# A change to a kernel

A Trainium2 kernel in raw Bass. Each change is traced through the code before it is run; then its result is given, and at the end why.

## The inputs

From the reference program:

~~~python
kernel_name = 'mk_pixart_seq_d4_seqx_r8_919e9a'
~~~

The reference program's inputs, by name, type and shape:

~~~text
x: float32 [8, 256, 128]
cond_1024: float32 [8, 128]
ctx_768: float32 [8, 1601, 96]
L0_xcond_ln1_w: float32 [128]
L0_xcond_ln1_b: float32 [128]
L0_xcond_g1_w: float32 [128, 128]
L0_xcond_g1_b: float32 [128]
L0_xcond_b1_w: float32 [128, 128]
L0_xcond_b1_b: float32 [128]
L0_xcond_ln2_w: float32 [128]
L0_xcond_ln2_b: float32 [128]
L0_xcond_g2_w: float32 [128, 128]
L0_xcond_g2_b: float32 [128]
L0_xcond_b2_w: float32 [128, 128]
L0_xcond_b2_b: float32 [128]
L0_xcond_sa_wq: float32 [128, 1024]
L0_xcond_sa_wkv: float32 [128, 2048]
L0_xcond_sa_wo: float32 [1024, 128]
L0_xcond_sa_bo: float32 [128]
L0_xcond_ca_lnc_w: float32 [96]
L0_xcond_ca_lnc_b: float32 [96]
L0_xcond_ca_wq: float32 [128, 1024]
L0_xcond_ca_wkv: float32 [96, 2048]
L0_xcond_ca_wo: float32 [1024, 128]
L0_xcond_ca_bo: float32 [128]
L0_xcond_ff_w1: float32 [128, 512]
L0_xcond_ff_b1: float32 [512]
L0_xcond_ff_w2: float32 [512, 128]
L0_xcond_ff_b2: float32 [128]
L1_xcond_W_ada: float32 [128, 768]
L1_xcond_b_ada: float32 [768]
L1_xcond_W_qkv: float32 [128, 384]
L1_xcond_b_qkv: float32 [384]
L1_xcond_W_proj: float32 [128, 128]
L1_xcond_b_proj: float32 [128]
L1_xcond_W_ctx: float32 [96, 128]
L1_xcond_b_ctx: float32 [128]
L1_xcond_W_q: float32 [128, 128]
L1_xcond_W_k: float32 [128, 128]
L1_xcond_W_v: float32 [128, 128]
L1_xcond_W_out: float32 [128, 128]
L1_xcond_b_out: float32 [128]
L1_xcond_W_fc1: float32 [128, 512]
L1_xcond_b_fc1: float32 [512]
L1_xcond_W_fc2: float32 [512, 128]
L1_xcond_b_fc2: float32 [128]
L2_xcond_n1_w: float32 [128, 256]
L2_xcond_n1_b: float32 [256]
L2_xcond_n2_w: float32 [128, 256]
L2_xcond_n2_b: float32 [256]
L2_xcond_n3_w: float32 [128, 256]
L2_xcond_n3_b: float32 [256]
L2_xcond_q1: float32 [128, 1024]
L2_xcond_k1: float32 [128, 1024]
L2_xcond_v1: float32 [128, 1024]
L2_xcond_o1_w: float32 [1024, 128]
L2_xcond_o1_b: float32 [128]
L2_xcond_q2: float32 [128, 1024]
L2_xcond_k2: float32 [96, 1024]
L2_xcond_v2: float32 [96, 1024]
L2_xcond_o2_w: float32 [1024, 128]
L2_xcond_o2_b: float32 [128]
L2_xcond_ff_w1: float32 [128, 1024]
L2_xcond_ff_b1: float32 [1024]
L2_xcond_ff_w2: float32 [512, 128]
L2_xcond_ff_b2: float32 [128]
L3_xcond_adaln_w: float32 [1152, 128]
L3_xcond_adaln_b: float32 [1152]
L3_xcond_qn_w: float32 [8]
L3_xcond_qn_b: float32 [8]
L3_xcond_kn_w: float32 [8]
L3_xcond_kn_b: float32 [8]
L3_xcond_ca_in_w: float32 [384, 128]
L3_xcond_ca_in_b: float32 [384]
L3_xcond_ca_out_w: float32 [128, 128]
L3_xcond_ca_out_b: float32 [128]
L3_xcond_cond_w: float32 [128, 96]
L3_xcond_cond_b: float32 [128]
L3_xcond_w1: float32 [512, 128]
L3_xcond_w3: float32 [512, 128]
L3_xcond_w2: float32 [128, 512]
~~~

## The kernel

This version passes the check below. Parts that the changes do not touch are left out, as marked.

~~~python
from contextlib import ExitStack
from dataclasses import dataclass
import concourse.bass as bass
from concourse import mybir
F32 = mybir.dt.float32
BF16 = mybir.dt.bfloat16
F16 = mybir.dt.float16
ALU = mybir.AluOpType
ACT = mybir.ActivationFunctionType
AX = mybir.AxisListType
P = 128
B, N, D = 8, 256, 128
M, DC = 1601, 96
H = 16
QT = N // P
CT = -(-M // P)
LAST = M - (CT - 1) * P
MP = CT * P
FF = 4
BANK = 512
RING, SLOTS, PROBS = 3, 2, 4
NK_SLOTS, QM_SLOTS, VS_SLOTS = 3, 2, 4
EPS0, EPS1 = 1e-5, 1e-6
class Attention:
    def __init__(self, sub, wide, cross, rope=False, src=None, time=0.0):
        self.sub, self.wide, self.cross, self.rope, self.src, self.time = sub, wide, cross, rope, src, time
        self.heads = 2 if wide else 4
        self.units = H // self.heads
        self.keys = M if cross else N
        self.kt = -(-self.keys // P)
        self.pairs = -(-self.kt // 2)
        self.halves = 1 if wide else 2
        self.chunks = self.pairs * self.halves
        self.scale = float((64 if wide else 8) ** -0.5)
# ... lines 35 to 37 left out
        self.kc = [(a, b - a) for a, b in zip(cuts, cuts[1:])]
        self.ops = 1 + len(self.kc)
        per = 4 if cross or not wide else 2
        self.vjobs = [(t, min(per, self.kt - t)) for t in range(0, self.kt, per)]
        self.jobs = self.wide_jobs() if wide else self.narrow_jobs()
        kinds = [kind for kind, _, _ in self.jobs]
        self.shift_job = kinds.index("shift")
# ... lines 45 to 55 left out
        end = [("sum", 0, 0)]
# ... lines 57 to 72 left out
    def tiles(self, pair):
        return range(2 * pair, min(2 * pair + 2, self.kt))
    def adds(self, pair):
        return 1 + 2 * pair - (pair == self.pairs - 1 and self.kt % 2)
WIDE = {0: Attention(0, True, False, rope=True, time=8.0), 1: Attention(1, True, True, rope=True, time=28.0),
        6: Attention(6, True, False, time=7.0), 7: Attention(7, True, True, time=26.0)}
NARROW = {3: Attention(3, False, False, time=6.0), 4: Attention(4, False, True, src=0, time=21.0),
          9: Attention(9, False, False, time=6.0), 10: Attention(10, False, True, src=1, time=21.0)}
ATT = {**WIDE, **NARROW}
FFN = {2: 0, 5: 1, 8: 2, 11: 3}
END = 12
NARROW_AT = {s: i for i, s in enumerate(NARROW)}
ATTS = [ATT[s] for s in sorted(ATT)]
BEFORE = {s: ATTS[i - 1] for i, s in enumerate([*sorted(ATT), END]) if i}
# ... lines 87 to 90 left out
    t, before = ATT.get(s), BEFORE[s]
# ... lines 92 to 115 left out
def takes_bank(kind):
    return kind not in QUIET
# ... lines 118 to 127 left out
    out, chunk, wide_at, narrow_at = [], 0, 0, 0
# ... lines 129 to 136 left out
UNITS, N_CHUNKS = make_units()
CHUNKS = [(un, c) for un in UNITS for c in range(un.t.chunks)]
AFTER = {"load": 1.5, "stats": 4.5, "ln": 1.2, "ctx": 1.0, "gate": 1.0, "src": 1.2, "keys": 1.0, "val": 1.2, "turn": 1.2,
         "back": 1.2, "project": 1.5, "ff": 0.2, "ffout": 1.5, "hn": 2.0, "queries": 1.2}
LEAD = {"op": (-2, 0.30), "low": (-2, 0.90), "max": (-1, 0.20), "shift": (-1, 0.28), "val": (0, 0.24)}
CLASS = {"op": "op", "low": "op", "max": "max", "shift": "shift", "val": "val", "sum": "sum"}
def make_order():
    out = []
    begins, ends, expanded, values_at, scores_at, scored, done = {}, {}, {}, {}, {}, {}, {}
# ... lines 146 to 150 left out
        at = free
# ... lines 152 to 154 left out
        order = sorted(early) + [m for m in range(len(prelude(s))) if m not in early]
# ... lines 156 to 188 left out
        first, value = scores_at[n], values_at[n, 0]
# ... lines 190 to 227 left out
        for j, kind in enumerate(kinds):
# ... lines 229 to 247 left out
    for un in UNITS:
# ... lines 249 to 254 left out
        for pair in range(t.pairs):
            values_at[n, pair] = clock + (pair + 0.6) * t.time / t.pairs
            put(values_at[n, pair], "values", n, pair)
        put(values_at[n, t.pairs - 1] + 0.0005, "close", n)
        clock += t.time
        place_scores(un)
        place_jobs(un)
# ... lines 262 to 292 stand in the diff
NQ, NK, NO, NV = 0, 4 * P, 8 * P, 12 * P
NCOLS = 12 * P + 4 * 32
# ... lines 295 to 329 left out
    def __init__(self, sem, steps, credit=0):
        self.sem, self.credit, self.base, self.total = sem, credit, {}, 0
        for key, n in steps:
            self.base[key] = self.total
            self.total += n
    def at(self, b, key, c=0):
        return b * self.total + (self.base[key] + c + self.credit)
    def ago(self, b, key, c=0):
        return b * self.total + (self.base[key] + c + self.credit - self.total)
def build(nc, a):
    with ExitStack() as ctx:
        def sb(name, shape, dt=F32):
            return ctx.enter_context(nc.sbuf_tensor(name, shape, dt))
        def psum(name, shape):
            return ctx.enter_context(nc.psum_tensor(name, shape, F32))
        def sem(name):
            return ctx.enter_context(nc.semaphore(name))
# ... lines 347 to 374 left out
        stats = sb("stats", [P, QT, 6])
# ... lines 376 to 379 left out
        h_t = sb("h_t", [D, 2, N])
        hn_sum = sb("hn_sum", [P, 32])
        hn_var = sb("hn_var", [P, 32])
        hn_rstd = sb("hn_rstd", [P, 32])
# ... lines 384 to 420 left out
        hn = ff_h_flat[:, 0:N].rearrange("p (h d) -> p h d", d=8)
        hn_cen = ff_g_flat[:, 0:N].rearrange("p (h d) -> p h d", d=8)
# ... lines 423 to 425 left out
        scores = psum("scores", [P, 2 * SLOTS, BANK])
# ... lines 427 to 437 left out
        def kinds_of(kind, n=1):
# ... lines 439 to 487 left out
        hn_step = per_prelude("hn_step", lambda s, u: 5 * (s == 9))
        hn_rstd_ready = per_prelude("hn_rstd_ready", lambda s, u: 2 * (s == 9))
# ... lines 490 to 508 left out
        def taken(b, one):
            r = slot_free[bank(one)]
            return r.sem, r.at(b, "pass", RING_AT[one][2] + 1)
        def full(b, one):
            return job_full.sem, job_full.at(b, "pass", RING_AT[one][0] + 1)
        def latest(ones):
            return {bank(one): one for one in sorted(ones, key=RING_AT.get)}.values()
        def item_of(s, u, kind, j=0):
# ... lines 517 to 521 left out
        def after_of(s):
            order = [*sorted(ATT), END]
# ... lines 524 to 528 left out
        def keys_from(t, u):
            if not t.cross:
                return (n_t if t.sub == 9 else h_t)[:, u, :]
            if t.src is not None or t.sub == 1:
                return src_t[:, u, :]
            return ctx_t[:, u, :]
        def kop_of(un):
# ... lines 536 to 543 stand in the diff
            return (x_nv if un.t.cross else nv_few)[:, un.u, :, :]
        def split_of(s, u, kind):
            if kind == "queries":
                return q_split[:, u, :, :]
            return x_nk if ATT[s].cross else k_few[:, u, :, :]
# ... lines 549 to 556 left out
        def reuse_attn(engine, b, un):
            if un.n == 0:
                return
            old = UNITS[un.n - 1]
# ... lines 561 to 570 left out
        def _(sp):
# ... lines 572 to 610 left out
            wides = [un for un in UNITS if un.t.wide]
            firsts = [un for un in wides if un.p == 0]
            def one_pass(b, more):
# ... lines 614 to 621 stand in the diff
                            if j == un.t.last_op:
                                wait(full(b, one))
                                load_weights(follows)
                            if j == un.t.last_val:
                                wait(full(b, one))
                                load_value_weights(follows)
                    elif one[0] == "copy":
# ... lines 629 to 631 left out
                        for h in range(2):
                            part = slice(64 * h, 64 * h + 64)
                            sp.dma_start(cop[part, h, 0:un.t.keys], kop[part, h, 0:un.t.keys]).then_inc(c_in[z].sem, 16)
# ... lines 635 to 707 left out
        def _(pool):
# ... lines 709 to 728 left out
            def program(b):
# ... lines 730 to 759 left out
                def add_weights(un, pair):
# ... lines 761 to 767 left out
                    for k in t.tiles(pair):
# ... lines 769 to 773 left out
                        before = probs[0:rows_, g % PROBS, 0:BANK] if k == 1 else total
                        if k > 1:
                            pool.wait_ge(weight_step.sem, weight_step.at(b, n, done))
# ... lines 777 to 779 left out
                def divide(un):
                    pool.wait_ge(*taken(b, ("job", un.n, un.t.sum_job)))
# ... lines 782 to 784 left out
                def mask_queries(un):
                    z = un.narrow_at % NK_SLOTS
                    pool.wait_ge(nq_in[z].sem, nq_in[z].at(b, un.n, 48))
                    if un.narrow_at >= QM_SLOTS:
                        old = narrow_before(un, QM_SLOTS)
                        pool.wait_ge(scores_full.sem, scores_full.at(b, old.n, old.t.chunks))
# ... lines 791 to 804 stand in the diff
        @block.tensor
        def _(pe):
# ... lines 807 to 817 left out
            def program(b):
                def stored(s, u, m):
                    pe.wait_ge(*taken(b, ("pre", s, u, m)))
                def pre(one):
# ... lines 822 to 932 left out
                def wide_job(one):
                    un, j = UNITS[one[1]], one[2]
                    t, u, n, z = un.t, un.u, un.n, un.n % 2
                    kind, i, k = t.jobs[j]
                    if not takes_bank(kind):
                        return
                    src = keys_from(t, u)
                    w_at = un.wide_at % 2
                    if j == 0:
                        if un.p == 0:
                            stored(t.sub, u, len(prelude(t.sub)) - 1)
                        pe.wait_ge(stage_in[w_at].sem, stage_in[w_at].at(b, n, 48 if t.rope else 32))
                    if kind == "max":
                        pe.wait_ge(*taken(b, ("job", n, op_job(t, k + 1))))
                    if kind == "shift":
                        pe.wait_ge(max_ready.sem, max_ready.at(b, n, 1))
                    if kind == "val" and i == 0:
                        pe.wait_ge(v_in[w_at].sem, v_in[w_at].at(b, n, 16))
                    if kind == "sum":
                        pe.wait_ge(weight_step.sem, weight_step.at(b, n, t.adds(t.pairs - 1)))
# ... lines 953 to 957 left out
                    elif kind == "op":
                        a0, w = t.kc[i - 1]
# ... lines 960 to 979 left out
                def narrow_job(one):
                    un, j = UNITS[one[1]], one[2]
                    t, n, z = un.t, un.n, un.narrow_at % NK_SLOTS
                    kind, i, k = t.jobs[j]
                    if j == 0:
                        pe.wait_ge(nk_in[z].sem, nk_in[z].at(b, n, 48))
                        pe.sem_inc(waited_pe, 1)
                        pe.wait_ge(masked.sem, masked.at(b, n, 1))
                    if kind == "shift":
                        pe.wait_ge(max_ready.sem, max_ready.at(b, n, 1))
                    free, value = room(one)
                    pe.wait_ge(free, value(b))
                    out = ring[:, bank(one), :]
                    if kind == "shift":
                        for q in range(QT):
                            last = mm(out[0:32, q * P:(q + 1) * P], max_cols[:, q, :], ident, True, True)
                    else:
                        h, q = i
                        a0, w = t.kc[k]
                        for m, qq in enumerate(range(QT) if q is None else [q]):
                            last = mm(out[:, m * w:(m + 1) * w], qm[:, un.narrow_at % QM_SLOTS, h, qq * P:(qq + 1) * P],
                                      nk[:, z, a0:a0 + w], True, True)
                    last.then_inc(job_full.sem, 1)
# ... lines 1003 to 1026 left out
                def weigh_values(n, pair):
                    un = UNITS[n]
                    t = un.t
                    if pair == 0:
# ... lines 1031 to 1038 left out
                        old, ago = unit_before(n, 1)
                        pe.wait_ge(o_copied.sem, (o_copied.ago if ago else o_copied.at)(b, old.n, 1))
                    pe.wait_ge(exp_done.sem, exp_done.at(b, n, (pair + 1) * t.halves))
                    v = values_of(un)
                    for k in t.tiles(pair):
                        r, at = t.rows(k), k % 2
                        for h in range(t.heads):
                            g = un.chunk + pair * t.halves + h // 2
                            slot = g % PROBS
# ... lines 1048 to 1050 left out
                            else:
                                c0 = NINE * (4 * un.p + h)
# ... lines 1053 to 1066 stand in the diff
        @block.scalar
        def _(act):
# ... lines 1069 to 1073 left out
            def copy(out, src, **kw):
                return act.activation(out, src, ACT.Identity, **kw)
            def program(b):
# ... lines 1077 to 1165 left out
                def shift_queries(one):
                    un = UNITS[one[1]]
                    if un.t.jobs[one[2]][0] != "shift":
                        return
                    act.wait_ge(*full(b, one))
                    for h in range(4):
                        last = copy(qm[0:32, un.narrow_at % QM_SLOTS, h, :], ring[0:32, bank(one), 0:N], scale=head_part[0:32, h:h + 1])
                    last.then_inc(*release(one))
                def exps(g):
# ... lines 1175 to 1178 left out
                    old, co, ago = chunk_before(g, PROBS)
                    act.wait_ge(av_done.sem, (av_done.ago if ago else av_done.at)(b, old.n, co // old.t.halves + 1))
                    if old.t.wide:
                        act.wait_ge(weight_step.sem, (weight_step.ago if ago else weight_step.at)(b, old.n, old.t.adds(co)))
# ... lines 1183 to 1190 left out
                    act.activation(to, src, ACT.Exp, scale=t.scale).then_inc(exp_done.sem, 1)
                def close(n):
                    un = UNITS[n]
                    if un.p == 0:
# ... lines 1195 to 1210 stand in the diff
        @block.vector
        def _(dve):
            for r in range(RING):
# ... lines 1214 to 1240 left out
            def program(b):
# ... lines 1242 to 1260 left out
                def norm(one):
                    _, s, u, m = one
                    n = norms_before(s, m) + 1
                    if s == 0:
                        dve.wait_ge(x_done.sem, x_done.at(b, (s, u), 1))
                    else:
                        done = [i for i, (k, _, _) in enumerate(prelude(s)[:m]) if k in ("project", "ffout")]
                        dve.wait_ge(*taken(b, ("pre", s, u, done[-1])))
                    dve.sem_inc(waited_dve, 1)
                    for q in range(QT):
                        last = dve.bn_stats(stats[:, q, :], x[:, u, q, :])
                    last.then_inc(stat.sem, 1)
                    dve.wait_ge(stat.sem, stat.at(b, (s, u), n))
                    dve.sem_inc(waited_dve, 1)
                    for q in range(QT):
                        last = dve.bn_aggr(mv[:, q, :], stats[:, q, :])
                    last.then_inc(mv_ready.sem, 1)
# ... lines 1278 to 1293 left out
                def context(one, j):
                    _, s, u, m = one
                    if j == 0:
                        dve.wait_ge(ctx_in_done.sem, ctx_in_done.at(b, (s, u), 32))
                        dve.sem_inc(waited_dve, 1)
                        for t, n in tiles:
                            last = dve.bn_stats(ctx_stats[0:n, t, :], ctx_in[0:n, t, :])
                        last.then_inc(ctx_stat.sem, 1)
                        dve.wait_ge(ctx_stat.sem, ctx_stat.at(b, (s, u), 1))
                        dve.sem_inc(waited_dve, 1)
                        for t, n in tiles:
                            last = dve.bn_aggr(ctx_mv[0:n, t, :], ctx_stats[0:n, t, :])
                        last.then_inc(ctx_mv_ready.sem, 1)
                    elif j == 4:
                        dve.wait_ge(ctx_mv_ready.sem, ctx_mv_ready.at(b, (s, u), 1))
                        dve.wait_ge(ctx_rstd_ready.sem, ctx_rstd_ready.at(b, (s, u), 1))
                        dve.wait_ge(*full(b, ("pre", s, u, m - 1)))
                        for t, n in tiles:
                            rows_ = ctx_in[0:n, t, :]
# ... lines 1313 to 1319 stand in the diff
                        for g in range(4):
                            part = slice(32 * g, 32 * g + 32)
                            last = dve.tensor_copy(narrow_b[part, 0:2, :], bias_in[part, :, g:16:4])
                        last.then_inc(bias_ready.sem, 1)
                    dve.wait_ge(ab_ready.sem, ab_ready.at(b, (0, 0), 1))
# ... lines 1325 to 1330 stand in the diff
                def headnorm(one, j):
                    _, s, u, m = one
                    def step(n):
# ... lines 1334 to 1339 stand in the diff
                        dve.tensor_copy(n_t[:, u, :], ring[:, r, 0:N]).then_inc(*release(one))
                        return
                    dve.tensor_copy(hn[:, :, :], ring[:, r, 0:N].rearrange("p (h d) -> p h d", d=8)).then_inc(*release(one))
                    dve.wait_ge(*taken(b, one))
                    dve.tensor_reduce(hn_sum[:, :], hn[:, :, :], AX.X, ALU.add).then_inc(hn_step.sem, 1)
                    step(1)
                    dve.scalar_tensor_tensor(hn_cen[:, :, :], spread_(hn_sum), -1.0 / 8, hn[:, :, :], ALU.mult, ALU.add)\
                        .then_inc(hn_step.sem, 1)
                    step(2)
                    dve.scalar_tensor_tensor(hn_sq[:, :, :], hn_cen[:, :, :], 1.0 / 8, hn_cen[:, :, :], ALU.mult, ALU.mult)\
# ... lines 1350 to 1357 stand in the diff
                        return
                    dve.wait_ge(*full(b, one))
                    dve.wait_ge(*taken(b, ("pre", s, u, m - 1)))
                    for n in range(2):
                        c = j - 1 + n
                        col = C_FFB + FFN[sub] * 8 + FF + c
# ... lines 1364 to 1366 left out
                def ff_output(one, sub):
                    _, s, u, m = one
# ... lines 1369 to 1377 left out
                def low_half(one, kind, j):
                    _, s, u, m = one
                    a0, w = (0, N) if kind == "queries" else ATT[s].kc[j]
# ... lines 1381 to 1383 left out
                    dve.scalar_tensor_tensor(to[:, 1, a0:a0 + w], ring[:, bank(one), 0:w],
                                             narrow_b[:, col, NARROW_AT[s]:NARROW_AT[s] + 1], to[:, 0, a0:a0 + w],
                                             ALU.add, ALU.subtract).then_inc(*release(one))
                def turn(one, q):
                    _, s, u, m = one
# ... lines 1389 to 1391 left out
                    dve.wait_ge(sums_ready.sem, sums_ready.at(b, (s, u), q + 1))
# ... lines 1393 to 1408 stand in the diff
                        modulate(one, sub)
                    elif kind == "hn":
                        headnorm(one, j)
                    elif kind in ("keys", "queries"):
                        low_half(one, kind, j)
                    elif kind == "turn":
                        turn(one, j)
                    elif kind == "project":
                        tokens(one)
                    elif kind == "ff":
                        feed_forward(one, sub, j)
                    elif kind == "ffout":
                        ff_output(one, sub)
# ... lines 1422 to 1448 left out
                def job(one):
                    un, j = UNITS[one[1]], one[2]
                    t, n = un.t, un.n
                    kind, i, k = t.jobs[j]
                    if kind == "op" and t.rope:
                        turn_pairs(one, un, j, i, k)
                    elif kind == "low":
                        low_parts(un, i)
                    elif kind == "max":
                        h, q = i
                        dve.wait_ge(*full(b, one))
                        w = t.kc[k][1]
                        at = 1 - h if t.wide else h
                        if q is None:
                            src = ring[:, bank(one), 0:QT * w].rearrange("p (q k) -> p q k", q=QT)
                            dst = max_part[:, n % 2, 2 * at:2 * at + 2, 0]
                        else:
                            src, dst = ring[:, bank(one), 0:w], max_part[:, n % 2, 2 * at + q, k:k + 1]
                        dve.tensor_reduce(dst, src, AX.X, ALU.max).then_inc(*release(one))
                    elif kind == "shift":
                        shifts(un)
                    elif kind == "sum":
                        invert(one, un)
# ... lines 1472 to 1477 left out
                def shifts(un):
                    if un.t.wide:
                        if un.wide_at:
                            old = wide_before(un)
                            dve.wait_ge(*full(b, ("job", old.n, old.t.shift_job)))
                        maxima(un, pair_cols[:, :, 0:65:64].rearrange("p q h -> p h q"))
                        return
                    if un.narrow_at:
                        old = narrow_before(un, 1)
                        dve.wait_ge(*full(b, ("job", old.n, old.t.shift_job)))
                    maxima(un, max_cols[:, :, :].rearrange("p q (h r) -> p h q r", r=8)[:, :, :, 0])
                def invert(one, un):
                    if un.wide_at >= 2:
# ... lines 1491 to 1500 stand in the diff
def _pad(w, n):
# ... lines 1502 to 1507 left out
def _wide_blob(wq, wk, wv, wo, rope):
    import numpy as np
    out = np.zeros((H // 2, P, STAGE if rope else SQS + P), np.float32)
    for g in range(H // 2):
        pair = slice(g * P, (g + 1) * P)
# ... lines 1513 to 1558 left out
    narrow = [
        (qkv[:, 0:P], qkv_b[0:P], qkv[:, P:2 * P], qkv_b[P:2 * P], qkv[:, 2 * P:], qkv_b[2 * P:], w(1, "W_proj")),
        (w(1, "W_q"), zero, w(1, "W_k"), zero, w(1, "W_v"), zero, w(1, "W_out")),
        (on_diagonal(w(3, "qn_w")), np.tile(w(3, "qn_b"), H), on_diagonal(w(3, "kn_w")), np.tile(w(3, "kn_b"), H),
         eye, zero, eye),
        (ca[:, 0:P], ca_b[0:P], ca[:, P:2 * P], ca_b[P:2 * P], ca[:, 2 * P:], ca_b[2 * P:], w(3, "ca_out_w").T),
    ]
    cols = np.zeros((P, C_END), f32)
    for m, (_, bias) in enumerate(mods):
# ... lines 1568 to 1577 left out
    for n, (_, bq, _, bk, _, _, _) in enumerate(narrow):
# ... lines 1579 to 1594 left out
    for n, one in enumerate(narrow):
# ... lines 1596 to 1602 left out
    for n, (wq, _, wk, _, wv, _, wo) in enumerate(narrow):
# ... lines 1604 to 1638 left out
~~~

## The check

Each version is built for the chip and then run in the instruction-level simulator with its race detector on. The run must end, and the outputs must be finite and agree with the reference within bounds. A version can fail by a data race, a semaphore race, a deadlock, NaN or inf, wrong values, a read of memory that it has not written, or a refusal by the build. The simulator fills memory that was never written with NaN and refuses most reads of bytes that still belong to an earlier tile.

## Change 1, to the kernel above

~~~diff
--- before.py
+++ after.py
@@ -262,31 +262,333 @@
         ends[t.sub, un.u] = values_at[n, t.pairs - 1] + (4.5 if t.wide else 1.5)
     for u in range(2):
         place_prelude(END, u, host)
-    return [what for _, _, what in sorted(out)]
-ORDER = make_order()
-def kind_of(one):
+    return sorted(out)
+def of_kind(s, kind):
+    return [m for m, (k, _, _) in enumerate(prelude(s)) if k == kind]
+def last_of(s, u):
+    return next(un for un in UNITS if un.t.sub == s and un.u == u and un.p == un.t.units - 1)
+def op_job(t, i):
+    return t.jobs.index(("op", i, 1 if t.rope else 0))
+def holds(one):
     if one[0] == "pre":
-        return prelude(one[1])[one[3]][0]
-    return UNITS[one[1]].t.jobs[one[2]][0] if one[0] == "job" else None
-def allot_banks():
-    held, left, seen = {}, [-1] * RING, {}
-    uses = [0] * RING
-    for i, one in enumerate(ORDER):
-        kind = kind_of(one)
-        if kind == "low":
-            un, j = UNITS[one[1]], one[2]
-            op = un.t.jobs.index(("op", un.t.jobs[j][1], 1 if un.t.rope else 0))
-            left[held.pop((un.n, op))] = i
-        if kind is None or not takes_bank(kind):
-            continue
-        r = min((left[r], r) for r in range(RING) if r not in held.values())[1]
-        seen[one] = len(seen), r, uses[r]
-        uses[r] += 1
-        left[r] = i
-        if kind == "op" and one[0] == "job" and (not UNITS[one[1]].t.rope or UNITS[one[1]].t.jobs[one[2]][2] == 1):
-            held[one[1], one[2]] = r
-    return seen, uses
-RING_AT, BANK_USES = allot_banks()
+        kind, sub, j = prelude(one[1])[one[3]]
+        on_act = kind in ("ctx", "src", "val", "back") or kind == "ff" and (FFN[sub] < 2 or j % 2 == 0)
+        return "ACT" if on_act else "DVE", one
+    t, j = UNITS[one[1]].t, one[2]
+    kind, i, k = t.jobs[j]
+    if kind == "op" and not (t.rope and k == 0):
+        return "DVE", ("job", one[1], t.jobs.index(("low", i, 0)))
+    return "ACT" if kind in ("shift", "val") else "DVE", one
+class Plan:
+    def __init__(self, static):
+        self.parts, self.streams, self.begun = {}, {}, {}
+        self.wide = [un for un in UNITS if un.t.wide]
+        self.narrow = [un for un in UNITS if not un.t.wide]
+        for time, i, one in static:
+            place = {"pre": self.pre, "job": self.job, "scores": self.scores, "values": self.values,
+                     "close": self.close, "scale": self.scale, "copy": self.copy, "expand": self.expand,
+                     "mask": self.mask}[one[0]]
+            place((time, i), one)
+    def part(self, engine, stream, due, what, dur, deps, lat=0.1):
+        self.parts[engine, what] = (dur, lat, deps)
+        self.streams.setdefault(engine, {}).setdefault(stream, []).append((due, what))
+    def chunk_parts(self, g):
+        un, c = CHUNKS[g]
+        out = [("PE", ("values", un.n, c // un.t.halves))]
+        if un.t.wide:
+            out.append(("POOL", ("values", un.n, c)))
+        return out
+    def pre(self, due, one):
+        _, s, u, m = one
+        kind, sub, j = prelude(s)[m]
+        t, before = ATT.get(s), BEFORE.get(s)
+        here = lambda k: ("pre", s, u, k)
+        pe, act, dve = ("PE", one), ("ACT", one), ("DVE", one)
+        def on(engine, dur, *deps, what=one, lat=0.1):
+            self.part(engine, "pre", due, what, dur, deps, lat)
+        if kind == "load":
+            on("DVE", 0.4)
+        elif kind == "stats":
+            first = ("first", s, u, m)
+            on("DVE", 0.8, what=first)
+            on("POOL", 1.0, ("DVE", first))
+            on("DVE", 1.25, ("POOL", one))
+        elif kind == "ln":
+            on("PE", 0.4, ("DVE", here(m - 1)))
+            on("DVE", 0.55, pe)
+        elif kind == "ctx":
+            if j in (0, 4):
+                first = ("first", s, u, m)
+                on("DVE", 5.2 if j == 0 else 6.0, *([("POOL", here(m - 4)), ("PE", here(m - 1))] if j else []), what=first)
+                if j == 0:
+                    on("POOL", 3.1, ("DVE", first))
+            deps = [("DVE", ("first", s, u, m))] if j == 4 else []
+            if j == 0 and u:
+                deps.append(("SP", ("pre", s, 0, m + 7)))
+            on("PE", 0.2 if j % 4 == 3 else 0.6, *deps)
+            on("ACT", 0.3 if j % 4 == 3 else 0.7, pe)
+            if j == 7:
+                on("SP", 1.4, pe, lat=5.0)
+        elif kind == "gate":
+            on("DVE", 0.7, what=("first", s, u, m))
+            on("PE", 0.7, ("DVE", ("first", s, u, m)))
+            on("DVE", 0.6, pe)
+        elif kind == "src":
+            old = last_of(s - 3, 1)
+            on("PE", 0.7, ("PE", ("values", old.n, old.t.pairs - 1)))
+            on("ACT", 0.62, pe)
+        elif kind in ("keys", "queries"):
+            deps = [("ACT", here(prelude(s).index(("src", s, j))))] if kind == "keys" and t.cross else \
+                [("DVE", here(of_kind(s, "hn" if s == 9 else "ln")[-1]))]
+            on("PE", 0.7 if kind == "keys" and t.cross else 0.45, *deps)
+            spread = [("SP", ("expand", last_of(s, 0).n - k)) for k in range(NK_SLOTS)] \
+                if kind == "keys" and t.cross and u and j == 0 else []
+            on("ACT", 0.62 if kind == "keys" and t.cross else 0.5, pe, *spread)
+            on("DVE", 0.66 if kind == "keys" and t.cross else 0.5, act)
+        elif kind == "val":
+            deps = []
+            if t.cross:
+                a1 = min(sum(t.vjobs[j]) * P, M)
+                deps = [("ACT", here(prelude(s).index(("src", s, next(k for k, (a0, w) in enumerate(t.kc) if a1 <= a0 + w)))))]
+            nt = t.vjobs[j][1]
+            on("PE", 0.26 * nt, *deps)
+            on("ACT", 0.29 * nt, pe)
+            if j == 0 and t.cross:
+                on("POOL", 0.9, pe)
+        elif kind == "hn":
+            on("PE", 0.4, ("DVE", here(m - 1) if j == 0 else ("second", s, u, m - 1)))
+            on("DVE", 0.45 if j else 2.6, pe)
+            if j == 0:
+                on("POOL", 5.9, dve)
+                on("DVE", 0.5, ("POOL", one), what=("second", s, u, m))
+        elif kind == "turn":
+            on("PE", 0.65, ("ACT", ("close", last_of(before.sub, u).n)))
+            on("DVE", 0.6, pe)
+        elif kind == "back":
+            on("PE", 0.4, ("DVE", here(m - 1)), ("DVE", here(m - 2)))
+            on("ACT", 0.5, pe)
+        elif kind == "project":
+            old = last_of(before.sub, u)
+            deps = [("POOL", ("scale", old.n))] if before.wide else [("ACT", here(m - 1))]
+            if before.wide and self.wide.index(old) >= 8:
+                deps.append(("SP", self.wo))
+            on("PE", 4.7 if before.wide else 1.3, *deps)
+            on("DVE", 0.9 if before.sub >= 9 else 0.45, pe)
+            if before.wide:
+                on("SP", 0.7, pe, lat=4.0)
+                self.wo = one
+        elif kind == "ff":
+            deps = []
+            if j == 0:
+                deps.append(("DVE", here(m - 1)))
+                if FFN[sub]:
+                    deps.append(("SP", self.ff))
+            on("PE", 0.9, *deps)
+            if FFN[sub] < 2 or j % 2 == 0:
+                on("ACT", 1.2, pe)
+            else:
+                on("DVE", 1.0, pe, ("ACT", here(m - 1)))
+        elif kind == "ffout":
+            ffs = of_kind(s, "ff")
+            on("PE", 2.7, *[("ACT" if FFN[sub] < 2 or k % 2 == 0 else "DVE", here(ffs[0] + k)) for k in range(len(ffs))])
+            on("DVE", 1.3 if s == END else 0.45, pe)
+            if u == 1 or s == END:
+                on("SP", 1.4, pe, *([dve] if s == END else []), lat=4.0)
+                self.ff = one
+    def job(self, due, one):
+        un, j = UNITS[one[1]], one[2]
+        t, n = un.t, un.n
+        kind, i, k = t.jobs[j]
+        pe = ("PE", one)
+        (self.wide_job if t.wide else self.narrow_job)(due, one, un, t, n, j, kind, i, k, pe)
+    def wide_job(self, due, one, un, t, n, j, kind, i, k, pe):
+        at = un.wide_at
+        w = N if i == 0 or not isinstance(i, int) else t.kc[i - 1][1]
+        if kind == "op":
+            deps = []
+            if j == 0 and un.p == 0:
+                deps.append(("DVE", ("pre", t.sub, un.u, len(prelude(t.sub)) - 1)))
+            if j == 0 and at >= 2:
+                old = self.wide[at - 2]
+                deps += [("SP", ("job", old.n, old.t.last_op)), ("PE", ("scores", old.chunk + old.t.chunks - 1))]
+            self.part("PE", "op", due, one, 0.1 + w * 0.00155, deps, 0.2)
+            if t.rope:
+                if k == 0:
+                    deps = [("DVE", ("job", n, op_job(t, i - 2)))] if i >= 2 else []
+                    self.part("DVE", "rope", due, one, 0.03 + w * 0.00142, [pe, *deps])
+                    return
+                self.part("DVE", "rope", due, one, 0.1 + w * 0.00284, [pe, ("DVE", ("job", n, j - 1))])
+            self.part("ACT", "op", due, one, 1.5 if i == 0 else 0.25 + w * 0.0019, [("DVE", one) if t.rope else pe])
+            if j == t.last_op:
+                self.part("SP", "load", due, one, 2.1 if t.rope else 1.4, [pe], 2.5)
+        elif kind == "low":
+            self.part("DVE", "low", due, one, 0.1 + w * 0.0028, [("ACT", ("job", n, op_job(t, i)))])
+        elif kind == "max":
+            deps = [("DVE", ("job", n, t.jobs.index(("low", k + 1, 0)))), ("DVE", ("job", n, t.jobs.index(("low", 0, 0))))]
+            self.part("PE", "max", due, one, 0.21 if t.cross else 0.3, deps, 0.2)
+            old = [("DVE", ("job", UNITS[n - 2].n, UNITS[n - 2].t.shift_job))] if n >= 2 else []
+            self.part("DVE", "max", due, one, 0.58 if t.cross else 0.68, [pe, *old])
+        elif kind == "shift":
+            maxima = [("DVE", ("job", n, m)) for m, (kk, _, _) in enumerate(t.jobs) if kk == "max"]
+            old = [("PE", ("job", self.wide[at - 1].n, self.wide[at - 1].t.shift_job))] if at else []
+            self.part("DVE", "shift", due, one, 0.2, maxima + old)
+            self.part("PE", "shift", due, one, 0.55, [("DVE", one)], 0.2)
+            self.part("ACT", "shift", due, one, 0.76, [pe])
+        elif kind == "val":
+            back = 2 if t.cross else VS_SLOTS
+            deps = []
+            if at >= back:
+                old = self.wide[at - back]
+                deps.append(("PE", ("values", old.n, old.t.pairs - 1)))
+            if at >= 2:
+                deps.append(("SP", ("job", self.wide[at - 2].n, self.wide[at - 2].t.last_val)))
+            nt = t.vjobs[i][1]
+            self.part("PE", "val", due, one, 0.27 * nt, deps, 0.15)
+            self.part("ACT", "val", due, one, 0.6 if nt == 4 else 0.38 if nt == 2 else 0.28, [pe])
+            if j == t.last_val:
+                self.part("SP", "v", due, one, 0.7, [pe], 2.5)
+        else:
+            self.part("PE", "sum", due, one, 0.55, [("POOL", ("values", n, t.pairs - 1))], 0.2)
+            old = [("POOL", ("scale", self.wide[at - 2].n))] if at >= 2 else []
+            self.part("DVE", "sum", due, one, 1.77, [pe, *old])
+    def narrow_job(self, due, one, un, t, n, j, kind, i, k, pe):
+        if kind == "max":
+            self.part("PE", "max", due, one, 0.21 if t.cross else 0.3, [("POOL", ("mask", n)), ("SP", ("expand", n))], 0.2)
+            old = [("DVE", ("job", n - 2, UNITS[n - 2].t.shift_job))]
+            self.part("DVE", "max", due, one, 0.58 if t.cross else 0.68, [pe, *old])
+            return
+        maxima = [("DVE", ("job", n, m)) for m in range(j)]
+        old = self.narrow[un.narrow_at - 1] if un.narrow_at else None
+        self.part("DVE", "shift", due, one, 0.2, maxima + ([("PE", ("job", old.n, old.t.shift_job))] if old else []))
+        self.part("PE", "shift", due, one, 0.55, [("DVE", one)], 0.2)
+        self.part("ACT", "shift", due, one, 1.6, [pe])
+    def scores(self, due, one):
+        g = one[1]
+        un, c = CHUNKS[g]
+        t, n = un.t, un.n
+        pair = c // t.halves
+        deps = []
+        if c == 0:
+            deps.append(("ACT", ("job", n, t.shift_job)))
+            if t.wide:
+                deps.append(("SP", ("copy", n)))
+        if g >= SLOTS:
+            deps.append(("ACT", ("scores", g - SLOTS)))
+        tiles = len(t.tiles(pair))
+        self.part("PE", "scores", due, one, (0.45 if t.wide else 0.23) * tiles, deps, 0.2)
+        deps = [("PE", one)]
+        if g >= PROBS:
+            deps += self.chunk_parts(g - PROBS)
+        self.part("ACT", "exp", due, one, 1.02 if tiles == 2 else 0.6, deps)
+    def values(self, due, one):
+        _, n, pair = one
+        un = UNITS[n]
+        t = un.t
+        deps = [("ACT", ("scores", un.chunk + pair * t.halves + k)) for k in range(t.halves)]
+        if pair == 0:
+            if t.wide:
+                deps.append(("ACT", ("job", n, t.last_val)))
+            elif un.p == 0:
+                deps += [("ACT", ("pre", t.sub, un.u, m)) for m in of_kind(t.sub, "val")]
+                if t.cross:
+                    deps.append(("POOL", ("pre", t.sub, un.u, of_kind(t.sub, "val")[0])))
+            if n:
+                deps.append(("ACT", ("close", n - 1)))
+        tiles = len(t.tiles(pair))
+        self.part("PE", "values", due, one, 0.53 * tiles, deps, 0.25)
+        if t.wide:
+            deps = [("ACT", ("scores", un.chunk + pair))]
+            if pair == 0 and un.wide_at:
+                old = self.wide[un.wide_at - 1]
+                deps.append(("PE", ("job", old.n, old.t.sum_job)))
+            adds = t.adds(pair) - (t.adds(pair - 1) if pair else 0)
+            self.part("POOL", "add", due, one, 1.3 * adds, deps)
+    def close(self, due, one):
+        n = one[1]
+        un = UNITS[n]
+        deps = [("PE", ("values", n, un.t.pairs - 1))]
+        if un.p == 0 and n:
+            old = UNITS[n - 1]
+            s = [*sorted(ATT), END][[*sorted(ATT), END].index(old.t.sub) + 1]
+            deps.append(("PE", ("pre", s, old.u, of_kind(s, "project" if old.t.wide else "turn")[-1])))
+        self.part("ACT", "close", due, one, 0.4, deps)
+    def scale(self, due, one):
+        un = UNITS[one[1]]
+        self.part("POOL", "scale", due, one, 0.75, [("DVE", ("job", un.n, un.t.sum_job)), ("ACT", ("close", un.n))])
+    def copy(self, due, one):
+        un = UNITS[one[1]]
+        self.part("SP", "copy", due, one, 1.4, [("ACT", ("job", un.n, un.t.last_op))], 2.2)
+    def expand(self, due, one):
+        un = UNITS[one[1]]
+        deps = []
+        if un.narrow_at >= NK_SLOTS:
+            old = self.narrow[un.narrow_at - NK_SLOTS]
+            deps.append(("PE", ("scores", old.chunk + old.t.chunks - 1)))
+        if un.p == 0:
+            s = un.t.sub
+            deps.append(("DVE", ("pre", s, un.u, of_kind(s, "queries")[0])))
+        self.part("SP", "expand", due, one, 4.1, deps, 2.2)
+    def mask(self, due, one):
+        un = UNITS[one[1]]
+        deps = [("SP", ("expand", un.n))]
+        if un.narrow_at >= QM_SLOTS:
+            old = self.narrow[un.narrow_at - QM_SLOTS]
+            deps.append(("PE", ("scores", old.chunk + old.t.chunks - 1)))
+        self.part("POOL", "mask", due, one, 1.95, deps)
+    def run(self):
+        engines = ["PE", "ACT", "DVE", "POOL", "SP"]
+        queues = {e: [[sorted(q), 0] for q in self.streams[e].values()] for e in engines}
+        order = {e: [] for e in engines}
+        done, busy = set(), {e: False for e in engines}
+        banks, seen, uses, owner = list(range(RING)), {}, [0] * RING, {}
+        events, now, left = [], 0.0, len(self.parts)
+        while left:
+            for e in engines:
+                if busy[e]:
+                    continue
+                best = None
+                for q in queues[e]:
+                    if q[1] == len(q[0]):
+                        continue
+                    due, what = q[0][q[1]]
+                    if best and best[0] <= due:
+                        continue
+                    if any(d not in done for d in self.parts[e, what][2]):
+                        continue
+                    if e == "PE" and what[0] in ("pre", "job") and not banks:
+                        continue
+                    best = due, what, q
+                if best is None:
+                    continue
+                _, what, q = best
+                q[1] += 1
+                dur, lat, _ = self.parts[e, what]
+                order[e].append(what)
+                self.begun[e, what] = now
+                busy[e] = True
+                if e == "PE" and what[0] in ("pre", "job"):
+                    r = banks.pop(0)
+                    seen[what] = len(seen), r, uses[r]
+                    uses[r] += 1
+                    owner[holds(what)] = r
+                events.append((now + dur, 0, e, what))
+                events.append((now + dur + lat, 1, e, what))
+            assert events, (left, [(e, [q[0][q[1]][1] for q in queues[e] if q[1] < len(q[0])]) for e in engines])
+            events.sort(key=lambda x: x[0])
+            now = events[0][0]
+            while events and events[0][0] <= now + 1e-9:
+                _, landed, e, what = events.pop(0)
+                if landed:
+                    done.add((e, what))
+                    left -= 1
+                    if (e, what) in owner:
+                        banks.append(owner.pop((e, what)))
+                else:
+                    busy[e] = False
+        self.end = now
+        return order, seen, uses
+PLAN = Plan(make_order())
+ORDER_OF, RING_AT, BANK_USES = PLAN.run()
 SQ, SK, SV, SQS, SKS, SO = 0, 256, 384, 512, 768, 896
 STAGE = SO + P
 W_Q, W_K, W_COLS = 0, P, 2 * P
@@ -536,8 +838,6 @@
             return (x_kop if un.t.cross else kop_few)[:, un.n % 2, :, :]
         def cop_of(un):
             return (x_cop if un.t.cross else cop_few)[:, un.n % 2, :, :]
-        def op_job(t, i):
-            return t.jobs.index(("op", i, 1 if t.rope else 0))
         def values_of(un):
             if un.t.wide:
                 return x_v[:, un.wide_at % 2, :, :] if un.t.cross else v_few[:, un.wide_at % VS_SLOTS, :, :]
@@ -614,8 +914,8 @@
                 def wait(what):
                     sp.wait_ge(*what)
                     sp.sem_inc(waited_sp, 1)
-                for one in ORDER:
-                    if one[0] == "job" and UNITS[one[1]].t.wide:
+                for one in ORDER_OF["SP"]:
+                    if one[0] == "job":
                         un, j = UNITS[one[1]], one[2]
                         if un.wide_at + 2 < len(wides) or more:
                             follows = wides[(un.wide_at + 2) % len(wides)]
@@ -791,14 +1091,14 @@
                     pool.tensor_tensor(qm[:, un.narrow_at % QM_SLOTS, :, :], nq[:, z, :].unsqueeze(1).broadcast_to([P, 4, N]),
                                        head_mask[:, :].unsqueeze(2).broadcast_to([P, 4, N]), ALU.mult)\
                         .then_inc(masked.sem, 1)
-                for one in ORDER:
+                for one in ORDER_OF["POOL"]:
                     if one[0] == "pre":
                         pre(one)
                     elif one[0] == "mask":
                         mask_queries(UNITS[one[1]])
                     elif one[0] == "scale":
                         divide(UNITS[one[1]])
-                    elif one[0] == "values" and UNITS[one[1]].t.wide:
+                    else:
                         add_weights(UNITS[one[1]], one[2])
             with pool.Fori(0, B // 2) as b:
                 program(b)
@@ -1053,14 +1353,14 @@
                                 vals, to = v[0:r, k, c0:c0 + 32], o_acc[h * 32:(h + 1) * 32, 0:N]
                             last = mm(to, vals, w, k == 0, k == t.kt - 1)
                     last.then_inc(av_done.sem, 1)
-                for one in ORDER:
+                for one in ORDER_OF["PE"]:
                     if one[0] == "pre":
                         pre(one)
                     elif one[0] == "job":
                         (wide_job if UNITS[one[1]].t.wide else narrow_job)(one)
                     elif one[0] == "scores":
                         make_scores(one[1])
-                    elif one[0] == "values":
+                    else:
                         weigh_values(one[1], one[2])
             with pe.Fori(0, B // 2) as b:
                 program(b)
@@ -1195,16 +1495,14 @@
                         reuse_attn(act, b, un)
                     act.wait_ge(av_done.sem, av_done.at(b, n, un.t.pairs))
                     copy(attn[:, un.p, :], o_acc[:, 0:N]).then_inc(o_copied.sem, 1)
-                for one in ORDER:
+                for one in ORDER_OF["ACT"]:
                     if one[0] == "pre":
                         pre(one)
-                    elif one[0] == "job" and UNITS[one[1]].t.wide:
-                        wide_job(one)
                     elif one[0] == "job":
-                        shift_queries(one)
+                        (wide_job if UNITS[one[1]].t.wide else shift_queries)(one)
                     elif one[0] == "scores":
                         exps(one[1])
-                    elif one[0] == "close":
+                    else:
                         close(one[1])
             with act.Fori(0, B // 2) as b:
                 program(b)
@@ -1313,7 +1611,7 @@
                             last = dve.tensor_scalar(rows_, rows_, ctx_mv[0:n, t, 0:1], ctx_rstd[0:n, t:t + 1],
                                                      ALU.subtract, ALU.mult)
                         last.then_inc(ctx_norm_ready.sem, 1)
-                def gate(one):
+                def gate_squares(one):
                     _, s, u, m = one
                     if u == 0:
                         dve.wait_ge(narrow_in, 16 * N_NARROW)
@@ -1325,6 +1623,8 @@
                     dve.tensor_tensor(gate_diag[:, :, :], ident.unsqueeze(1).broadcast_to([P, 3, P]),
                                       ab[:, u, 24:27].unsqueeze(2).broadcast_to([P, 3, P]), ALU.mult)\
                         .then_inc(diag_ready.sem, 1)
+                def gate(one):
+                    _, s, u, m = one
                     dve.wait_ge(*full(b, one))
                     dve.tensor_copy(gate_rows[:, u, :, :], ring[:, bank(one), 0:3 * P].rearrange("p (a d) -> p a d", a=3))\
                         .then_inc(*release(one))
@@ -1334,6 +1634,10 @@
                         dve.wait_ge(hn_step.sem, hn_step.at(b, (s, u), n))
                     def spread_(v):
                         return v[:, :].unsqueeze(2).broadcast_to([P, 32, 8])
+                    if one[0] == "second":
+                        dve.wait_ge(hn_rstd_ready.sem, hn_rstd_ready.at(b, (s, u), 2))
+                        dve.tensor_tensor(hn[:, :, :], hn_cen[:, :, :], spread_(hn_rstd), ALU.mult).then_inc(hn_step.sem, 1)
+                        return
                     r = bank(one)
                     dve.wait_ge(*full(b, one))
                     if j == 1:
@@ -1350,8 +1654,6 @@
                         .then_inc(hn_step.sem, 1)
                     step(3)
                     dve.tensor_reduce(hn_var[:, :], hn_sq[:, :, :], AX.X, ALU.add).then_inc(hn_step.sem, 1)
-                    dve.wait_ge(hn_rstd_ready.sem, hn_rstd_ready.at(b, (s, u), 2))
-                    dve.tensor_tensor(hn[:, :, :], hn_cen[:, :, :], spread_(hn_rstd), ALU.mult).then_inc(hn_step.sem, 1)
                 def feed_forward(one, sub, j):
                     _, s, u, m = one
                     if FFN[sub] < 2 or j % 2 == 0:
@@ -1393,16 +1695,22 @@
                     dve.tensor_tensor(o_rows[:, q, :].rearrange("p (h d) -> p h d", d=8), out[:, :, 0:8],
                                       sums_inv[:, q, :].unsqueeze(2).broadcast_to([P, H, 8]), ALU.mult)\
                         .then_inc(*release(one))
+                def begin(one):
+                    _, s, u, m = one
+                    kind, sub, j = prelude(s)[m]
+                    if kind == "stats":
+                        norm(one)
+                    elif kind == "ctx":
+                        context(one, j)
+                    elif kind == "gate":
+                        gate_squares(one)
                 def pre(one):
                     _, s, u, m = one
                     kind, sub, j = prelude(s)[m]
                     if kind == "load":
                         load(u)
                     elif kind == "stats":
-                        norm(one)
                         center(one)
-                    elif kind == "ctx":
-                        context(one, j)
                     elif kind == "gate":
                         gate(one)
                     elif kind == "ln":
@@ -1491,10 +1799,12 @@
                         dve.wait_ge(wide_out.sem, wide_out.at(b, wide_before(wide_before(un)).n, 1))
                     dve.wait_ge(*full(b, one))
                     dve.reciprocal(o_inv[:, un.wide_at % 2, :], ring[:, bank(one), 0:N]).then_inc(*release(one))
-                for one in ORDER:
-                    if one[0] == "pre":
+                for one in ORDER_OF["DVE"]:
+                    if one[0] == "first":
+                        begin(one)
+                    elif one[0] in ("pre", "second"):
                         pre(one)
-                    elif one[0] == "job":
+                    else:
                         job(one)
             with dve.Fori(0, B // 2) as b:
                 program(b)
~~~

### Trace

1. Inventory, in diff order.
- `make_order` returns timed entries. `allot_banks` becomes `holds`, `Plan` and `Plan.run`, giving `ORDER_OF`, `RING_AT` and `BANK_USES`; this touches the 3 ring banks and every engine's program order.
- `op_job` moves to module level.
- SP, POOL, PE, ACT and DVE each walk their own list.
- DVE `gate` splits into `gate_squares` and `gate`. `headnorm` gains a "second" entry (`hn`, `hn_step`, `hn_rstd_ready`). `norm`, `context` and `gate_squares` run from `begin`.

2. Order inside a stream. Can two entries with one due value swap? `queues` sorts `(due, what)`, so ties go by name: "first" < "pre" < "second". For `stats`, `first` calls `norm` and `pre` calls `center`. For `gate`, squares come before the bank read. For `hn`, `pre` (steps 1 to 4) comes before `second`. Each is the former body order.

3. Bank indices. On PE every "pre" or "job" start pops a bank: `seen[what] = len(seen), r, uses[r]`. The first three entries get (0,0,0), (1,1,0), (2,2,0). Index 0 counts PE fills in PE order, which is what `job_full.at(..., RING_AT[one][0] + 1)` needs, since PE increments `job_full` in its own order and matmuls complete in order. In a middle trip, a bank returns to `banks` only when its `holds` part has landed, and then receives `uses[r]` = k after use k-1. `full` waits on the new fill, `taken` on value `RING_AT[one][2] + 1`.

4. Does `holds` name the real releaser? A split op is released by `low_half` or the unit's low job: `("job", n, index(("low", i, 0)))`, on DVE. A rope op with k == 0 is released by its own DVE part. Shift and val go to ACT; max and sum to DVE through `.then_inc(*release(one))`. For feed-forward, `FFN[sub] < 2 or j % 2 == 0` gives ACT, and DVE's `feed_forward` returns in exactly that case. ACT and DVE increments on one bank's semaphore are chained through PE's refill, which waits in `room`. That order survives separate lists.

5. Can `max` run before low job 0 has finished? PE waits `taken` of `op_job(t, k + 1)` only. The DVE "low" stream is FIFO and places low 0 ahead of low k+1. DVE is strict FIFO in execution by the Trainium skill's page on TensorE queues, and the plan also lists low 0 as a dependency. The later release follows the earlier low job in that queue.

6. `shift` and the two slots of `max_part`. `max_part[:, n % 2]` is written for n while shift n-1 may be pending; it uses the other slot. Reuse by n needs shift n-2, listed as `UNITS[n - 2].t.shift_job`. `max_cols` and `pair_cols` are still guarded by `full` on the old shift job. For n = 0 and 1 no old reader exists in the pass.

7. Head norm. DVE runs copy, reduce (1), center (2), square (3), variance (4), with waits between them. POOL's part depends on the DVE `pre` part. `second` waits `hn_rstd_ready` at 2, writes `hn`, and increments to 5 = `5 * (s == 9)`. The earlier readers of `hn` are the reduce and the center, covered by `step(1)` and `step(2)`. PE for j == 1 is planned after `("second", s, u, m - 1)`. Jobs may now run between the halves. The printed job writes do not touch `ff_h_flat` or `ff_g_flat`; other `pre` items cannot pass in the FIFO stream.

8. Stats and gate. `stats` and `mv` belong to one stream, so the next `norm` follows this `center`. `gate_diag` is written in `first`; the bank is read in `pre` after `full`. The next gate is behind it in the same stream. No printed wait is lost.

9. Liveness. Separate orders are safe if every runtime wait is a modelled dependency, or is ordered by time anyway. The counterpart to test is `context`, j == 0, u == 1: it waits `ctx_in_done` at 32, but the plan gives DVE's `first` no SP dependency; only PE's j == 0 has `("SP", ("pre", s, 0, m + 7))`. Can DVE park ahead of something that PE's ctx 7 of u = 0 needs? A cycle could close through a PE entry before ctx 7 (u = 0) that waits on a DVE entry after `first` of u = 1. In the plan DVE spends 6.0 on `first` for j = 4, during which rope, low and max entries with earlier dues pile up, while ctx 4..7 on PE need about 2.1. With that backlog ctx 7 tends to be placed before u = 1's `first` starts. The exact dues depend on left-out placement lines, so a cycle is possible but not shown.

10. Slot reuse at PE and ACT. `("op", j == 0)` depends on the load and on the last scores of `wide[at - 2]`, which protects `kop`/`cop` at `n % 2`. Runtime counterparts are `stage_in` and the left-out waits. `exps` waits `av_done` and `weight_step` for chunk g - 4, matched by `chunk_parts(g - PROBS)`. Values pair 0 depends on `close` n-1, matched by `o_copied`. Narrow reuse: `mask` waits `scores_full` of two narrow units before, in both places. `self.wo` and `self.ff` are set before first use: the first feed-forward has `FFN[sub]` 0, and `index(old) >= 8` is first met for u = 1.

11. Dispatch. SP handles "job" for wide units only: narrow units add no SP job part, and `last_op` and `last_val` add exactly one each. POOL's `else` sees only "values", added under `if t.wide`. ACT's `else` sees "close"; PE's `else` "values"; DVE's `else` "job". No entry reaches a wrong branch. "ctx" has DVE parts only as "first" for j in (0, 4), the same two cases `context` handles.

12. Pass boundary. Each list contains the whole pass, so per-pass totals are unchanged, and `BANK_USES` sums the uses per bank. The first fill of a bank in the next pass waits for its last release in the former one. No tensor's shape or allocation changes.

13. Weighing. The printed index, release and buffer chains close. The riskiest new access is DVE's early `ctx_in` read for u = 1: its data is guarded by `ctx_in_done`, and only its unmodelled wait leaves a deadlock risk, which the printed lines do not establish. A left-out reuse that leaned on the common order would be a race. The forecast is a pass, with deadlock as the nearest alternative.

Verdict before the run: it passes the check (chance of passing: 66 in 100).

### Result

The version read memory that it had not written, or went out of bounds.

~~~text
RuntimeError: Attempt to read data for sbuf tensor h_t (id: 39) accessed memory that's uninitialized
~~~

## Trying a fix

The message names h_t, read before anything wrote it. `keys_from` gives `h_t[:, u, :]` to a wide self-attention job, so `val` of unit 0 reads it. PE waits for the prelude (`stored(...)`) only at `j == 0`. The common order likely placed that job before `val`. `Plan.wide_job` now puts `val` in its own stream; for `at` 0 both slot conditions are false and `deps` is empty. An idle PE therefore takes `val` while op 0 still awaits `("DVE", ("pre", ...))`, and its only runtime waits, `v_in` and a bank, do not cover h_t. The repair can order `val` behind job 0 on PE. A dependency on `t.last_op` does so for every first unit, including cross attention's `ctx_t` and `src_t`; later units' `val` jobs follow in the FIFO stream.

~~~diff
--- before.py
+++ after.py
@@ -437,5 +437,5 @@
         elif kind == "val":
             back = 2 if t.cross else VS_SLOTS
-            deps = []
+            deps = [] if un.p else [("PE", ("job", n, t.last_op))]
             if at >= back:
                 old = self.wide[at - back]
~~~

For each first unit, PE now emits every `val` behind op 0, whose `stored` wait covers the prelude's write of h_t. No op depends on its own unit's `val`, so the plan gains no cycle, and bank counts still come from PE's order. The risks left are a reuse in left-out ACT or DVE lines that leaned on the common order, and the unmodelled `ctx_in_done` wait. A pass is somewhat more likely than not. Chance of passing: 60 in 100.

The patched version passed the check.

The pass confirms that ordering `val` behind the unit's ops removes the read; no chip ran it. The patch cures the fault, but adds more order than h_t needs: job 0 carries the wait, yet the dependency on `t.last_op` also holds the first units' `val` jobs behind the later ops. A `stored` wait of its own, with a matching dependency, would also do. The try's claim for `ctx_t` and `src_t` rests on left-out lines, and so does the order of op 0 before `t.last_op` and of one unit's `val` jobs before the next unit's: the streams are sorted by due times that are not printed.

## Why change 1 failed

The rule that decides: on its own engine, a wait protects only what is issued after it. Before the change, the single `ORDER` most likely put the job with the `stored` wait ahead of `"val"`; the placement lines are left out. A chip could be harmed: the Trainium skill's architecture overview says that engines synchronize only through semaphores, so PE could multiply leftover bytes.

The trace in hindsight. No step followed the PE dependencies in the `"val"` branch of `Plan.wide_job`; step 11 only counted the SP part that the branch adds at `last_val`. Step 9 tested one direction only: "Separate orders are safe if every runtime wait is a modelled dependency". It did not ask whether some order that the common list had supplied now had neither a wait nor a dependency in its place. Step 8's "No printed wait is lost" is true of the text, but a wait that stays in place can stop protecting a job that moves ahead of it.

Step 13's claim that the buffer chains close is therefore false, and so is its choice of the early `ctx_in` read as the riskiest new access: that read has its own wait on `ctx_in_done`, while the printed `"val"` lines wait for `v_in` and not for the norm.

Step 9 gives ctx 4 to 7 on PE as about 2.1, which holds: the durations sum to 3 × 0.6 + 0.2 = 2.0, and the last part lands 0.1 later. The deadlock suspected there rests on a dependency that the patched version does not add either, and that version passed, so no hang followed in its order.

To carry over. When one common program order is split into independently ordered streams, take each job whose inputs were guarded only by an earlier job's wait on the same engine, and check that it either has its own wait, in an order that cannot deadlock on it, or is still ordered behind the job that waits. Start with unit 0, where the reuse dependencies are empty.
